# A change to a kernel

A Trainium2 kernel in raw Bass. Each change is traced through the code before it is run; then its result is given, and at the end why.

## The inputs

From the reference program:

~~~python
kernel_name = 'mk_seq_postln_d1_jaxref_r8_7db3f8'
_drawn_inputs = setup_inputs
def setup_inputs(seed: int=0):
    np.random.seed(seed)
    _w = jnp.asarray
    def _L0_attn_setup():
        import jax, jax.numpy as jnp
        import numpy as np
        N_HEADS = 16
        key = jax.random.key(seed)
        ks = jax.random.split(key, 8)
        B, T, D = (2, 256, 128)
        hd, rank = (D // N_HEADS, 32)
        std = 0.02
        inp = {'x': jax.random.normal(ks[0], (B, T, D), jnp.float32), 'Wq': jax.random.normal(ks[1], (D, D), jnp.float32) * std, 'bq': jnp.zeros((D,), jnp.float32), 'Wk': jax.random.normal(ks[2], (D, D), jnp.float32) * std, 'bk': jnp.zeros((D,), jnp.float32), 'Wv': jax.random.normal(ks[3], (D, D), jnp.float32) * std, 'bv': jnp.zeros((D,), jnp.float32), 'Wo': jax.random.normal(ks[4], (D, D), jnp.float32) * std, 'bo': jnp.zeros((D,), jnp.float32), 'U': jnp.linalg.qr(jax.random.normal(ks[5], (hd, rank), jnp.float32))[0], 'V': jnp.linalg.qr(jax.random.normal(ks[6], (hd, rank), jnp.float32))[0]}
        return inp
    _L0_attn_in = _L0_attn_setup()
    def _L0_ffn_setup():
        import jax, jax.numpy as jnp
        import numpy as np
        D_MODEL = 128
        NUM_EXPERTS = 8
        HIDDEN = 512
        TOP_K = 2
        key = jax.random.key(seed)
        ks = jax.random.split(key, 6)
        x = jax.random.normal(ks[0], (2, 128, D_MODEL), dtype=jnp.float32)
        gate_w = jax.random.normal(ks[1], (NUM_EXPERTS, D_MODEL), dtype=jnp.float32) * (1.0 / np.sqrt(D_MODEL))
        w1 = jax.random.normal(ks[2], (NUM_EXPERTS, HIDDEN, D_MODEL), dtype=jnp.float32) * (1.0 / np.sqrt(D_MODEL))
        b1 = jax.random.normal(ks[3], (NUM_EXPERTS, HIDDEN), dtype=jnp.float32) * 0.01
        w2 = jax.random.normal(ks[4], (NUM_EXPERTS, D_MODEL, HIDDEN), dtype=jnp.float32) * (1.0 / np.sqrt(HIDDEN))
        b2 = jax.random.normal(ks[5], (NUM_EXPERTS, D_MODEL), dtype=jnp.float32) * 0.01
        return {'x': x, 'gate_w': gate_w, 'w1': w1, 'b1': b1, 'w2': w2, 'b2': b2}
    _L0_ffn_in = _L0_ffn_setup()
    _d = {'L0_attn_x': _L0_attn_in['x'], 'L0_attn_Wq': _L0_attn_in['Wq'], 'L0_attn_bq': _L0_attn_in['bq'], 'L0_attn_Wk': _L0_attn_in['Wk'], 'L0_attn_bk': _L0_attn_in['bk'], 'L0_attn_Wv': _L0_attn_in['Wv'], 'L0_attn_bv': _L0_attn_in['bv'], 'L0_attn_Wo': _L0_attn_in['Wo'], 'L0_attn_bo': _L0_attn_in['bo'], 'L0_attn_U': _L0_attn_in['U'], 'L0_attn_V': _L0_attn_in['V'], 'L0_ffn_gate_w': _L0_ffn_in['gate_w'], 'L0_ffn_w1': _L0_ffn_in['w1'], 'L0_ffn_b1': _L0_ffn_in['b1'], 'L0_ffn_w2': _L0_ffn_in['w2'], 'L0_ffn_b2': _L0_ffn_in['b2']}
    _x0 = _d['L0_attn_x']
    _d['L0_attn_x'] = jax.random.normal(jax.random.fold_in(jax.random.key(seed), 1), (16, 512, 128), dtype=_x0.dtype)
    del _x0
    return _d
def setup_inputs(seed=0):
    import zlib
    import numpy as np
    out = dict(_drawn_inputs(seed))
    spreads = {'L0_attn_bq': (0.0, 0.8),
     'L0_attn_bk': (0.0, 0.8),
     'L0_attn_bv': (0.0, 0.1),
     'L0_attn_bo': (0.0, 0.1)}
    factors = {'L0_attn_Wq': 8.0,
     'L0_attn_Wk': 8.0,
     'L0_attn_Wv': 3.771,
     'L0_ffn_b1': 8.0,
     'L0_ffn_b2': 8.0}
    for name, (base, spread) in spreads.items():
        noise = np.random.default_rng([zlib.crc32(name.encode()), seed]).standard_normal(out[name].shape)
        drawn = base * np.exp(spread * noise) if base else spread * noise
        out[name] = jnp.asarray(drawn.astype(out[name].dtype))
    for name, factor in factors.items():
        out[name] = (out[name] * factor).astype(out[name].dtype)
    return out
~~~

## The kernel

This version passes the check below. Parts that the changes do not touch are left out, as marked.

~~~python
import concourse.bass as bass
from concourse import mybir
import struct
from contextlib import ExitStack
B, T, D = 16, 512, 128
H, R = 16, 8
E, HID = 8, 512
P = 128
QT = T // P
HB = HID // P
EPS = 1e-5
HG = 4
UNITS = H * QT
# ... lines 14 to 16 left out
MAX_ROW = 96
STACK = MAX_ROW + 3
P_RING = 16
AV_LAG = 7
CAP = B * T + P
TILES = 2 * B * T // P + E
ROW = D + 2
TOP_STEPS = 19
V_COLS = R + 1
Q_RUNS = ((0, 0, 3), (3, 0, 2), (5, 0, 1))
K_RUNS = ((0, 0, 3), (3, 1, 2), (5, 2, 1))
def av_schedule():
    at = {}
    for j in range(UNITS // 4):
        for half, off in enumerate((0, 2) if j % QT else (1, 3)):
            last, slot = divmod(4 * j + AV_LAG + off, UNITS)
            at.setdefault(slot, []).append((j, half, bool(last)))
# ... lines 34 to 50 left out
def is_first(b):
    return isinstance(b.i, int) and b.c == -2
def wait(engine, sem, value):
    if isinstance(value, int) and value <= 0:
        return
    engine.wait_ge(sem, value)
def build_layer(nc, x, wq, bq, wk, bk, wv, bv, wo, bo, u, v, gate_w, w1, b1, w2, b2, out):
# ... lines 58 to 64 left out
    x1_d = nc.dram_tensor("x1_d", (B * T, D), fp32, kind="Internal").ap()
    routed_d = nc.dram_tensor("routed_d", (E * CAP + P, ROW), fp32, kind="Internal").ap()
    y_d = nc.dram_tensor("y_d", (2 * B * T, D), fp32, kind="Internal").ap()
    i32 = mybir.dt.int32
    top = ExitStack()
    def sem(name):
        return top.enter_context(nc.semaphore(name))
    with top:
        def sb(name, shape, dt=fp32):
            return top.enter_context(nc.sbuf_tensor(name, shape, dt))
# ... lines 75 to 88 left out
        tile_no = sb("tile_no", [1, TILES])
        next_row_i = sb("next_row_i", [1, E], i32)
        tile_expert = sb("tile_expert", [1, TILES], i32)
        tile_row = sb("tile_row", [1, TILES], i32)
        W1, W2, B1, B2 = slice(0, HID), slice(HID, 2 * HID), slice(2 * HID, 2 * HID + HB), slice(2 * HID + HB, 2 * HID + HB + D)
        experts = sb("experts", [P, E, B2.stop])
        att = ExitStack()
        with att:
            def asb(name, shape, dt=fp32):
                return att.enter_context(nc.sbuf_tensor(name, shape, dt))
# ... lines 99 to 102 left out
            x_in = [asb(f"x_in{n}", [P, QT, D]) for n in range(2)]
            x_res = [asb(f"x_res{n}", [P, QT, D]) for n in range(2)]
            x_bo = asb("x_bo", [P, QT, D])
# ... lines 106 to 121 left out
            res = asb("res", [P, QT, D])
# ... lines 123 to 130 left out
            before = asb("before", [P, P], bf16)
# ... lines 132 to 154 left out
            b1_n = asb("b1_n", [E * HB, P])
            w1_n = probs[:, 0:P_RING // 2, :].rearrange("p n (h d) -> p (n h) d", d=D)
            w2_n = probs[:, P_RING // 2:P_RING, :]
            tile_no_i = asb("tile_no_i", [1, TILES], i32)
# ... lines 159 to 164 left out
            past, past_jump = (probs[0:1, n:n + 4, :].rearrange("p n t -> p (n t)")[:, 0:TILES * E].rearrange("p (t e) -> p t e", e=E) for n in (0, 4))
            table_f = asb("table_f", [1, 3, TILES])
# ... lines 167 to 177 left out
            st_ps = [att.enter_context(nc.psum_tensor(f"st_ps{n}", [P, T], fp32)) for n in range(2)]
            sm_ps = [att.enter_context(nc.psum_tensor(f"sm_ps{n}", [P, 2, T], fp32)) for n in range(2)]
            av_ps = att.enter_context(nc.psum_tensor("av_ps", [P, T], fp32))
            misc_ps = att.enter_context(nc.psum_tensor("misc_ps", [P, T], fp32))
# ... lines 182 to 196 left out
            with nc.Block() as block:
                @block.sync
                def _(sp):
# ... lines 200 to 205 left out
                    sp.dma_start(bo_b[:, :], bo.rearrange("(a n) -> a n", a=1).to_broadcast([P, D])).then_inc(bo_loaded, 16)
# ... lines 207 to 215 left out
                def _(pool):
# ... lines 217 to 246 left out
                    nc.gpsimd.iota(tile_no_i[:, :], pattern=[[1, TILES]], base=0, channel_multiplier=0).then_inc(place_ready, 1)
                @block.tensor
                def _(pe):
                    pe.wait_ge(const_ready, 3)
                    pe.wait_ge(vu_loaded, 32)
                    for n in range(2):
                        last = nc.tensor.matmul(misc_ps[:, n * R:(n + 1) * R], rep[:, :, :].rearrange("p h d -> p (h d)"),
                                                vu[:, n, :], start=True, stop=True)
                    last.then_inc(pe_setup, 1)
# ... lines 256 to 259 left out
                    nc.tensor.transpose(st_ps[1][:, E:E + E * HB], b1_n[:, :], ident[0:E * HB, 0:E * HB])
# ... lines 261 to 275 left out
                def _(dve):
# ... lines 277 to 280 left out
                    mask_h = head_mask[:, :].unsqueeze(1).to_broadcast([P, R, H])
                    mask_r = head_mask[:, :].unsqueeze(2).to_broadcast([P, H, R])
                    nc.vector.tensor_tensor(v_rh[:, :, :], vu_rep[:, 0, :].unsqueeze(2).to_broadcast([P, R, H]), mask_h, ALU.mult).then_inc(dve_setup, 1)
                    nc.vector.tensor_tensor(v_hr[:, :, :], vu_rep[:, 0, :].unsqueeze(1).to_broadcast([P, H, R]), mask_r, ALU.mult).then_inc(dve_setup, 1)
                    nc.vector.tensor_tensor(u_hr[:, :, :], vu_rep[:, 1, :].unsqueeze(1).to_broadcast([P, H, R]), mask_r, ALU.mult).then_inc(dve_setup, 1)
                    dve.wait_ge(b_loaded, 48)
                    nc.vector.tensor_copy(bv_wide[:, :], bcols[:, 2:3].to_broadcast([P, P])).then_inc(dve_setup, 1)
# ... lines 288 to 290 left out
                    nc.vector.tensor_copy(experts[:, :, B1], st_ps[1][:, E:E + E * HB].rearrange("p (e h) -> p e h", h=HB)).then_inc(dve_setup, 1)
# ... lines 292 to 307 left out
            names = ("xt_done q_done k_done v_done maxt_done yt_done ynt_done wo_done st_done sm_done av_done "
                     "xt_sb q_sb k_sb ynt_sb y_ready exp_done "
# ... lines 310 to 347 left out
            with nc.Block() as block:
                @block.tensor
                def _(pe):
                    def body(b, cur, nxt, proj, prev, prev2):
                        n1, n2, p1, p2 = b + 1, b + 2, b + -1, b + -2
                        def misc(s):
# ... lines 354 to 358 left out
                            if s == 7 and proj:
# ... lines 360 to 362 left out
                                for t in range(QT):
                                    last = nc.tensor.transpose(misc_ps[:, t * P:(t + 1) * P], x_in[n2.parity][:, t, :], ident[:, :])
                                last.then_inc(S["xt_done"], 1)
                            if s == 10 and proj:
                                pe.wait_ge(S["xt_sb"], n2.count(1, 1))
# ... lines 368 to 376 left out
                            if s == 19 and prev:
                                pe.wait_ge(S["yn_sb"], p1.count(HG, 4))
                                for t in range(QT):
                                    last = nc.tensor.transpose(misc_ps[:, t * P:(t + 1) * P], y_norm[:, t, :, :].rearrange("p h r -> p (h r)"), ident[:, :])
                                last.then_inc(S["ynt_done"], 1)
                            if s == 22 and prev:
                                pe.wait_ge(S["ynt_sb"], p1.count(1, 1))
                                for t in range(QT):
                                    last = nc.tensor.matmul(misc_ps[:, t * P:(t + 1) * P], y_t[:, t * P:(t + 1) * P], wo_t[:, :], start=True, stop=True)
                                last.then_inc(S["wo_done"], 1)
                            if s == 25 and prev2:
# ... lines 388 to 390 left out
                                for t in range(QT + 1):
                                    for k in range(t):
                                        last = nc.tensor.matmul(misc_ps[:, t * E:(t + 1) * E], ones[:, :], chosen_any[p2.parity][:, k, :],
# ... lines 394 to 397 left out
                                last.then_inc(S["rank_done"], 1)
# ... lines 399 to 403 left out
                            if s == 33 and nxt:
                                wait(pe, S["yn_sb"], b.count(HG, 1) if cur else 0)
                                wait(pe, S["k_sb"], n2.count(1, 1) if proj else 0)
                                wait(pe, S["xt_sb"], n1.count(1, 1))
                                for t in range(QT):
                                    last = nc.tensor.matmul(misc_ps[:, t * P:(t + 1) * P], x_t[n1.parity][:, t * P:(t + 1) * P], wv_t[:, :], start=True, stop=True)
                                last.then_inc(S["v_done"], 1)
# ... lines 411 to 418 left out
                            if s == 47 and prev:
# ... lines 420 to 422 left out
                                for t in range(QT):
                                    last = nc.tensor.transpose(misc_ps[:, t * P:(t + 1) * P], rows[p1.parity][0][:, t, 0:D], ident[:, :])
                                last.then_inc(S["x1t_done"], 1)
                            if s == 51 and prev:
                                pe.wait_ge(S["x1t_sb"], p1.count(1, 1))
                                for t in range(QT):
                                    last = nc.tensor.matmul(misc_ps[:, t * E:(t + 1) * E], x1_t[:, t * P:(t + 1) * P], gate_t[:, :], start=True, stop=True)
                                last.then_inc(S["logits_done"], 1)
# ... lines 431 to 434 left out
                        def y_transpose(n, hg):
                            pe.wait_ge(S["y_ready"], n.count(HG, hg + 1))
                            for t in range(QT):
                                last = nc.tensor.transpose(misc_ps[:, t * P:(t + 1) * P], y_sb[hg % 2][:, t * P:(t + 1) * P], ident[:, :])
                            last.then_inc(S["yt_done"], 1)
                        def av(n, j, half):
# ... lines 441 to 448 left out
                            for g in range(HG):
                                last = nc.tensor.matmul(av_ps[32 * g:32 * g + V_COLS, queries], v_one[n.parity][:, kb, HG * hg + g, :],
                                                        probs[:, (4 * j + g) % P_RING, queries], start=(kb == 0 and half == 0), stop=(kb == QT - 1 and half == 1),
                                                        tile_position=(0, 32 * g))
                            if half == 1:
                                last.then_inc(S["av_done"], 1)
                        idle_scores = nxt and not cur
                        if not idle_scores and isinstance(b.i, int) and b.c == 0:
                            pe.wait_ge(experts_copied, 2 * E)
                        def transpose_expert(e):
# ... lines 459 to 461 left out
                            for h in range(HB):
                                nc.tensor.transpose(st_ps[0][:, h * P:(h + 1) * P], w1_n[:, e * HB + h, :], ident[:, :])
                                last = nc.tensor.transpose(st_ps[1][:, h * P:(h + 1) * P], w2_n[:, e, h * P:(h + 1) * P], ident[:, :])
                            last.then_inc(experts_ps, 1)
                        for s in range(UNITS):
# ... lines 467 to 477 left out
                            if nxt:
# ... lines 479 to 483 left out
                                last = nc.tensor.matmul(sm_ps[(s // 2) % 2][:, s % 2, :], q_stack[n1.parity][0:MAX_ROW, h, g * P:(g + 1) * P],
                                                        k_stack[n1.parity][0:MAX_ROW, h, :], start=True, stop=True)
                                if s % 2 == 1:
                                    last.then_inc(S["sm_done"], 1)
# ... lines 488 to 492 left out
                def _(act):
                    def body(b, cur, nxt, proj, prev, prev2):
# ... lines 495 to 499 left out
                        def copy_expert(e):
                            act.wait_ge(experts_ps, e + 1)
                            nc.scalar.activation(experts[:, e, W1], st_ps[0][:, :], ACT.Copy).then_inc(experts_copied, 1)
                            nc.scalar.activation(experts[:, e, W2], st_ps[1][:, :], ACT.Copy).then_inc(experts_copied, 1)
                        for s in range(UNITS):
# ... lines 505 to 508 left out
                            if s == 8 and proj:
                                act.wait_ge(S["xt_done"], n2.count(1, 1))
                                wait(act, S["v_done"], b.count(1, 1))
                                nc.scalar.activation(x_t[n2.parity][:, :], misc_ps[:, :], ACT.Copy).then_inc(S["xt_sb"], 1)
# ... lines 513 to 524 left out
                            if s == 60 and prev:
                                act.wait_ge(S["x1_ready"], p1.count(QT, QT))
                                nc.scalar.activation(rows[p1.parity][1][:, :, 0:D], rows[p1.parity][0][:, :, 0:D], ACT.Copy).then_inc(S["copied"], 1)
# ... lines 528 to 543 left out
                def _(dve):
                    def body(b, cur, nxt, proj, prev, prev2):
# ... lines 546 to 550 left out
                        def y_normalise(n, hg):
# ... lines 552 to 556 left out
                            nc.vector.tensor_tensor(y_norm[:, :, HG * hg:HG * hg + HG, :], ps[:, :, :, 0:R],
                                                    inv_sum[:, hg, :, :].unsqueeze(3).to_broadcast([P, QT, HG, R]), ALU.mult).then_inc(S["yn_sb"], 1)
# ... lines 559 to 569 left out
                        def scale_out(n):
# ... lines 571 to 573 left out
                            for t in range(QT):
                                nc.vector.tensor_scalar(rows[n.parity][0][:, t, 0:D], res[:, t, :], mean_var[:, t, 0:1], rstd[:, t:t + 1],
                                                        ALU.subtract, ALU.mult).then_inc(S["x1_ready"], 1)
                        def choose(n, k):
                            lg = misc_ps[:, 0:QT * E].rearrange("p (t e) -> p t e", e=E)
                            wide = lambda t: t[:, :].unsqueeze(2).to_broadcast([P, QT, E])
# ... lines 580 to 614 left out
                            elif k in (18, 19):
                                step = nc.vector.tensor_tensor(rw[k - 18][:, :, D], best[k - 18][:, :], pair_inv[:, :], ALU.mult)
# ... lines 617 to 621 left out
                        def route(n, k):
# ... lines 623 to 630 left out
                            if k == 0:
                                step = nc.vector.tensor_tensor(slot[:, :, :], before_tile, next_row[:, :].unsqueeze(1).to_broadcast([P, QT, E]), ALU.add)
# ... lines 633 to 640 left out
                            elif k == 7:
                                for w in range(2):
                                    step = nc.vector.tensor_copy(rw[w][:, :, D + 1].bitcast(i32), place_f[:, w, :])
# ... lines 644 to 650 left out
                        for s in range(UNITS):
# ... lines 652 to 670 left out
                            if s == 34 and nxt:
                                dve.wait_ge(S["v_done"], n1.count(1, 1))
                                wait(dve, S["av_done"], b.count(16, 0))
                                nc.vector.tensor_tensor(v_one[n1.parity][:, :, :, 0:R], misc_ps[:, :].rearrange("p (t h r) -> p t h r", t=QT, h=H),
                                                        bv_b[:, :].rearrange("p (h r) -> p h r", h=H).unsqueeze(1).to_broadcast([P, QT, H, R]),
# ... lines 676 to 708 left out
                    step(8, nc.vector.tensor_tensor(past[:, :, :], last_tile[:, :].unsqueeze(1).to_broadcast([1, TILES, E]),
                                                    tile_no[:, :].unsqueeze(2).to_broadcast([1, TILES, E]), ALU.is_le))
                    step(9, nc.vector.tensor_reduce(table_f[:, 0, :], past[:, :, :], AX.X, ALU.add))
                    step(10, nc.vector.tensor_scalar(tile_expert[:, :], table_f[:, 0, :], float(E - 1), None, ALU.min))
                    step(11, nc.vector.tensor_tensor(past_jump[:, :, :], past[:, :, :], jump[:, :].unsqueeze(1).to_broadcast([1, TILES, E]), ALU.mult))
# ... lines 714 to 717 left out
                def _(pool):
                    def body(b, cur, nxt, proj, prev, prev2):
# ... lines 720 to 728 left out
                        if prev:
                            pool.wait_ge(xres_loaded[p1.parity], p1.count_parity(16, 16))
                            wait(pool, S["res_ready"], p1.count(1, 0))
                            nc.gpsimd.tensor_tensor(x_bo[:, :, :], x_res[p1.parity][:, :, :], bo_b[:, :].unsqueeze(1).to_broadcast([P, QT, D]),
# ... lines 733 to 749 left out
                        if prev2:
                            for w in range(2):
                                for t in range(QT):
                                    nc.gpsimd.indirect_dma_start(
                                        routed_d, bass.IndirectOffsetOnAxis(ap=slot_i[p2.parity][:, w, t:t + 1], axis=0),
                                        rows[p2.parity][w][:, t, :], None).then_inc(scattered[p2.parity], 16)
                    for k, (clear, n) in enumerate(((clear_q, 0), (ones_k, 0), (clear_q, 1), (ones_k, 1))):
                        clear(nc.gpsimd, n).then_inc(cleared_pool, 1)
                        pool.wait_ge(cleared_pool, k + 1)
                    schedule(pool, body)
                @block.sync
                def _(sp):
                    def body(b, cur, nxt, proj, prev, prev2):
                        n1, n2, p1, p2 = b + 1, b + 2, b + -1, b + -2
                        row_of = {n: sp.snap(n.row()) if not isinstance(n.i, int) else n.row() for n in (n2, b, p1)}
                        def tokens(dram, n):
                            return dram[bass.ds(row_of[n], T), :].rearrange("(t p) d -> p t d", p=P)
                        def max_rows(n, half):
                            sp.wait_ge(S["maxsplit_done"], n.count(2, half + 1))
                            for part in range(3):
                                sp.dma_start(q_stack[n.parity][MAX_ROW + part:MAX_ROW + part + 1, half * H // 2:(half + 1) * H // 2, :].rearrange("a h (t p) -> a (h t) p", p=P),
                                             max_parts[half][:, part, :]).then_inc(maxrow_loaded[half], 16)
                        def stacks(n, hg):
                            heads = slice(HG * hg, HG * hg + HG)
                            for slot, part, count in K_RUNS:
                                source = k_parts_d[n.parity][part * R:(part + 1) * R, heads, :].rearrange("(c r) h t -> c r h t", c=1)
                                sp.dma_start(k_stack[n.parity][slot * R:(slot + count) * R, heads, :],
                                             source.to_broadcast([count, R, HG, T])).then_inc(stack_loaded[hg], 16)
                            for slot, part, count in Q_RUNS:
                                sp.dma_start(q_stack[n.parity][slot * R:(slot + count) * R, heads, :],
                                             q_parts_d[n.parity][part * R:(part + count) * R, heads, :]).then_inc(stack_loaded[hg], 16)
                        if is_first(b):
                            sp.wait_ge(cleared, 1)
                            sp.wait_ge(cleared_pool, 2)
                        if is_first(p1):
                            sp.wait_ge(cleared, 2)
                            sp.wait_ge(cleared_pool, 4)
                        if proj and not is_first(b) and not is_first(p1):
                            wait(sp, S["xt_done"], b.count(1, 1))
                            sp.dma_start(x_in[n2.parity][:, :, :], tokens(x_rows, n2)).then_inc(x_loaded[n2.parity], 16)
                        if nxt:
                            wait(sp, S["sm_done"], b.count(32, 32))
                            stacks(n1, HG - 1)
                        if cur:
                            wait(sp, S["xbo_ready"], p1.count(1, 0))
                            sp.dma_start(x_res[b.parity][:, :, :], tokens(x_rows, b)).then_inc(xres_loaded[b.parity], 16)
                            max_rows(b, 1)
                        if proj:
                            for parts_d, parts, done in ((q_parts_d, q_parts, 1), (k_parts_d, k_parts, 2)):
                                sp.wait_ge(S["split_done"], n2.count(2, done))
                                sp.dma_start(parts_d[n2.parity].rearrange("(s r) h t -> s (r h) t", r=R).rearrange("s p t -> p s t"),
                                             parts[:, :, :]).then_inc(S["parts_stored"], 16)
                        if prev:
                            sp.wait_ge(S["x1_ready"], p1.count(QT, QT))
                            sp.dma_start(tokens(x1_d, p1), rows[p1.parity][0][:, :, 0:D]).then_inc(x1_stored[p1.parity], 16)
                        if nxt:
                            max_rows(n1, 0)
                        if proj:
                            sp.wait_ge(S["parts_stored"], n2.count(32, 32))
                            stacks(n2, 0)
                            stacks(n2, 1)
                            wait(sp, S["sm_done"], n1.count(32, 24))
                            stacks(n2, 2)
                        if is_first(b):
                            sp.dma_start(w1_n, w1.rearrange("e (h p) d -> p (e h) d", p=P)).then_inc(experts_loaded, 16)
                            sp.dma_start(w2_n, w2.rearrange("e d h -> d e h")).then_inc(experts_loaded, 16)
                            sp.dma_start(experts[:, :, B2], b2.rearrange("(a e) d -> a e d", a=1).to_broadcast([P, E, D])).then_inc(b2_loaded, 16)
                    schedule(sp, body)
                    sp.wait_ge(b2_loaded, 16)
                    sp.wait_ge(table_step, 1)
                    for e in range(E):
                        end = sp.value_load(next_row_i[0:1, e:e + 1], min_val=e * CAP, max_val=e * CAP + B * T)
                        sp.dma_start(routed_d[bass.ds(end, P), :], pad_rows[:, :]).then_inc(pads_stored, 16)
                    sp.wait_ge(pads_stored, 16 + 16 * E)
                    for n in range(2):
                        sp.wait_ge(x1_stored[n], 16 * (B // 2))
                        sp.wait_ge(scattered[n], B // 2 * 8 * 16)
        moe, fin = ExitStack(), ExitStack()
        x1_sb = fin.enter_context(nc.sbuf_tensor("x1_sb", [P, B, QT, D], fp32))
        x1_back = sem("x1_back")
        with moe:
# ... lines 831 to 839 stand in the diff
            y_out = [msb(f"y_out{n}", [P, D]) for n in range(RING)]
            up_ps = [moe.enter_context(nc.psum_tensor(f"up_ps{n}", [P, HID], fp32)) for n in range(4)]
            down_ps = [moe.enter_context(nc.psum_tensor(f"down_ps{n}", [P, D], fp32)) for n in range(2)]
            xt_ps = [moe.enter_context(nc.psum_tensor(f"xt_ps{n}", [P, P], fp32)) for n in range(2)]
            names = "xt_done xt_out w_copied up_done biased relu_out down_done y_bias_done y_done"
            M = {n: sem("moe_" + n) for n in names.split()}
            rows_loaded = [sem(f"rows_loaded{n}") for n in range(RING)]
            y_scattered = [sem(f"y_scattered{n}") for n in range(RING)]
            def loop_tiles(engine, step):
                for u in range(RING):
                    step(0, u)
                with engine.Fori(1, TILES // RING - 1) as i:
                    for u in range(RING):
                        step(i, u)
                for u in range(RING):
                    step(TILES // RING - 1, u)
            def before_last(i, u):
                return (i, u - 2) if u >= 2 else (i - 1, u + RING - 2)
            with nc.Block() as block:
                @block.sync
                def _(sp):
                    def load(i, u):
                        row = sp.value_load(tile_row[0:1, bass.ds(i * RING + u, 1)], min_val=0, max_val=E * CAP)
                        wait(sp, y_scattered[u], i * 16)
                        sp.dma_start(x_rows_sb[u][:, :], routed_d[bass.ds(row, P), :]).then_inc(rows_loaded[u], 16)
                        if isinstance(i, int) and i:
                            per_tile = B // RING
                            for b in range(u * per_tile, (u + 1) * per_tile):
                                sp.dma_start(x1_sb[:, b, :, :], x1_d[b * T:(b + 1) * T, :].rearrange("(t p) d -> p t d", p=P)).then_inc(x1_back, 16)
                    loop_tiles(sp, load)
                    for n in range(RING):
                        sp.wait_ge(y_scattered[n], 16 * (TILES // RING))
                @block.tensor
# ... lines 873 to 894 stand in the diff
                        pi, pu = before_last(i, u)
                        ni, nu = (i, u + 1) if u < RING - 1 else (i + 1, 0)
                        has_last = not (isinstance(i, int) and i == 0 and u < 2)
                        has_next = not (isinstance(i, int) and i == TILES // RING - 1 and u == RING - 1)
                        if has_next:
                            x_transpose(ni, nu)
                        up(i, u)
                        if has_last:
                            down(pi, pu)
# ... lines 904 to 935 stand in the diff
                        ni, nu = (i, u + 1) if u < RING - 1 else (i + 1, 0)
                        has_last = not (isinstance(i, int) and i == 0 and u < 2)
                        has_next = not (isinstance(i, int) and i == TILES // RING - 1 and u == RING - 1)
# ... lines 939 to 947 stand in the diff
                    x_out(0, 0)
                    loop_tiles(dve, step)
                    for u in (RING - 2, RING - 1):
                        y(TILES // RING - 1, u)
                @block.gpsimd
                def _(pool):
                    def weight(i, u):
                        pool.wait_ge(M["y_bias_done"], i * RING + (u + 1))
                        wait(pool, y_scattered[u], i * 16)
                        wait(pool, M["y_done"], i * RING + u)
                        nc.gpsimd.tensor_tensor(y_out[u][:, :], y_bias[u % 2][:, :], x_rows_sb[u][:, D:D + 1].to_broadcast([P, D]),
                                                ALU.mult).then_inc(M["y_done"], 1)
                    def scatter(u):
                        nc.gpsimd.indirect_dma_start(y_d, bass.IndirectOffsetOnAxis(ap=x_rows_sb[u][:, D + 1:D + 2].bitcast(i32), axis=0),
                                                     y_out[u][:, :], None, bounds_check=2 * B * T - 1, oob_is_err=False).then_inc(y_scattered[u], 16)
                    def step(i, u):
                        weight(i, u)
                        if not (isinstance(i, int) and i == 0 and u == 0):
                            scatter((u - 1) % RING)
                    loop_tiles(pool, step)
                    pool.wait_ge(M["y_done"], TILES)
                    scatter(RING - 1)
        with fin:
            def fsb(name, shape, dt=fp32):
                return fin.enter_context(nc.sbuf_tensor(name, shape, dt))
            y_in = [[fsb(f"y_in{n}_{w}", [P, QT, D]) for w in range(2)] for n in range(4)]
            f_sum = [fsb(f"f_sum{n}", [P, QT, D]) for n in range(2)]
            f_res = [fsb(f"f_res{n}", [P, QT, D]) for n in range(4)]
            f_stats = fsb("f_stats", [P, QT, 6])
            f_mv = [fsb(f"f_mv{n}", [P, QT, 2]) for n in range(2)]
            f_ve = [fsb(f"f_ve{n}", [P, QT]) for n in range(2)]
            f_rstd = [fsb(f"f_rstd{n}", [P, QT]) for n in range(2)]
            f_shift = [fsb(f"f_shift{n}", [P, QT]) for n in range(2)]
            f_out = [fsb(f"f_out{n}", [P, QT, D]) for n in range(4)]
            F = {n: sem("fin_" + n) for n in "sum res stats mv ve rstd shift out".split()}
            f_loaded = [sem(f"f_loaded{n}") for n in range(4)]
            f_stored = [sem(f"f_stored{n}") for n in range(4)]
            def loop_batches(engine, step):
                for u in range(4):
                    step(0, u)
                with engine.Fori(1, B // 4 - 1) as i:
                    for u in range(4):
                        step(i, u)
                for u in range(4):
                    step(B // 4 - 1, u)
            def last_batch(i, u):
                if u:
                    return i, u - 1
                return None if isinstance(i, int) and i == 0 else (i - 1, 3)
            def batch_rows(dram, first, engine):
                if not isinstance(first, int):
                    first = engine.snap(first)
                return dram[bass.ds(first, T), :].rearrange("(t p) d -> p t d", p=P)
            with nc.Block() as block:
                @block.sync
                def _(sp):
                    def load(i, u):
                        sources = [batch_rows(y_d, (i * 4 + u) * T + w * B * T, sp) for w in range(2)]
                        wait(sp, F["sum"], i * 4 + (u - 3))
                        for w in range(2):
                            sp.dma_start(y_in[u][w][:, :, :], sources[w]).then_inc(f_loaded[u], 16)
                    loop_batches(sp, load)
                @block.gpsimd
                def _(pool):
                    def rstd_of(i, u):
                        pool.wait_ge(F["mv"], (i * 4 + (u + 1)) * QT)
                        nc.gpsimd.tensor_tensor(f_ve[u % 2][:, :], f_mv[u % 2][:, :, 1], eps_t[:, :], ALU.add).then_inc(F["ve"], 1)
                        pool.wait_ge(F["ve"], i * 4 + (u + 1))
                        wait(pool, F["out"], (i * 4 + (u - 1)) * QT)
                        nc.gpsimd.tensor_tensor(f_rstd[u % 2][:, :], f_ve[u % 2][:, :], neg_half[:, :], ALU.pow).then_inc(F["rstd"], 1)
                    def step(i, u):
                        pool.wait_ge(f_loaded[u], i * 32 + 32)
                        wait(pool, F["res"], i * 4 + (u - 1))
                        nc.gpsimd.tensor_tensor(f_sum[u % 2][:, :, :], y_in[u][0][:, :, :], y_in[u][1][:, :, :], ALU.add).then_inc(F["sum"], 1)
                        if last_batch(i, u):
                            rstd_of(*last_batch(i, u))
                    loop_batches(pool, step)
                    rstd_of(B // 4 - 1, 3)
                @block.vector
                def _(dve):
# ... lines 1028 to 1033 left out
                    def step(i, u):
                        dve.wait_ge(F["sum"], i * 4 + (u + 1))
                        wait(dve, F["out"], (i * 4 + (u - 3)) * QT)
                        rows = x1_sb[:, bass.ds(i * 4 + u, 1), :, :].rearrange("p b t d -> p (b t) d")
# ... lines 1038 to 1072 left out
def kernel(**inputs):
# ... lines 1074 to 1082 left out
    args.append(nc.dram_tensor("out", (B, T, D), mybir.dt.float32, kind="ExternalOutput").ap())
    build_layer(nc, *args)
    return run_bass_kernel_spmd(nc, [arrays], core_ids=[0]).results[0]["out"]
~~~

## The check

Each version is built for the chip and then run in the instruction-level simulator with its race detector on. The run must end, and the outputs must be finite and agree with the reference within bounds. A version can fail by a data race, a semaphore race, a deadlock, NaN or inf, wrong values, a read of memory that it has not written, or a refusal by the build. The simulator fills memory that was never written with NaN and refuses most reads of bytes that still belong to an earlier tile. The race detector takes semaphore waits and drains, with what follows from them, as order. Queue order serves between TensorE's matmuls and transposes, except in the row-tile case below; on another engine it does not order a compute instruction's write after an earlier compute instruction's read, whatever the distance. It also counts as data races, when nothing orders them, two engines on one PSUM bank and 32-partition quadrant, reads included; two matmuls from different row tiles of one tiling mode into one bank and quadrant; and two Pool instructions in which different Q7 cores both read or both write the same 16 partitions, the cores being counted from each operand's start partition. A wait on an engine's compute instruction covers its earlier compute instructions. Most reads of SBUF or PSUM bytes last written under another tensor's name are refused, padding included.

## Change 1, to the kernel above

~~~diff
--- before.py
+++ after.py
@@ -831,9 +831,10 @@
             def msb(name, shape, dt=fp32):
                 return moe.enter_context(nc.sbuf_tensor(name, shape, dt))
             RING = 8
+            W_AHEAD = 3
             x_rows_sb = [msb(f"x_rows_sb{n}", [P, ROW]) for n in range(RING)]
             xt_sb = [msb(f"xt_sb{n}", [P, P]) for n in range(2)]
-            w_cur = [msb(f"w_cur{n}", [P, B2.stop]) for n in range(4)]
+            w_cur = [msb(f"w_cur{n}", [P, B2.stop]) for n in range(RING)]
             hidden = [msb(f"hidden{n}", [P, HB, P]) for n in range(4)]
             hidden_r = [msb(f"hidden_r{n}", [P, HB, P]) for n in range(4)]
             y_bias = [msb(f"y_bias{n}", [P, D]) for n in range(2)]
@@ -873,22 +874,20 @@
                 def _(pe):
                     def x_transpose(i, u):
                         pe.wait_ge(rows_loaded[u], i * 16 + 16)
-                        wait(pe, M["xt_out"], i * RING + (u - 1))
                         nc.tensor.transpose(xt_ps[u % 2][:, :], x_rows_sb[u][:, 0:D], ident[:, :]).then_inc(M["xt_done"], 1)
                     def up(i, u):
                         pe.wait_ge(M["xt_out"], i * RING + (u + 1))
-                        pe.wait_ge(M["w_copied"], i * RING + (u + 1))
-                        wait(pe, M["biased"], i * RING + (u - 3))
+                        if isinstance(i, int) and i == 0 and u < W_AHEAD:
+                            pe.wait_ge(M["w_copied"], u + 1)
                         for h in range(HB):
-                            last = nc.tensor.matmul(up_ps[u % 4][:, h * P:(h + 1) * P], w_cur[u % 4][:, h * P:(h + 1) * P], xt_sb[u % 2][:, :],
+                            last = nc.tensor.matmul(up_ps[u % 4][:, h * P:(h + 1) * P], w_cur[u][:, h * P:(h + 1) * P], xt_sb[u % 2][:, :],
                                                     start=True, stop=True)
                         last.then_inc(M["up_done"], 1)
                     def down(i, u):
                         pe.wait_ge(M["relu_out"], i * RING + (u + 1))
-                        wait(pe, M["y_bias_done"], i * RING + (u - 1))
                         for h in range(HB):
                             last = nc.tensor.matmul(down_ps[u % 2][:, :], hidden_r[u % 4][:, h, :],
-                                                    w_cur[u % 4][:, HID + h * D:HID + (h + 1) * D],
+                                                    w_cur[u][:, HID + h * D:HID + (h + 1) * D],
                                                     start=(h == 0), stop=(h == HB - 1))
                         last.then_inc(M["down_done"], 1)
                     def step(i, u):
@@ -904,32 +903,32 @@
                     x_transpose(0, 0)
                     loop_tiles(pe, step)
                     for u in (RING - 2, RING - 1):
+                        pe.wait_ge(M["y_bias_done"], TILES - RING + u - 1)
                         down(TILES // RING - 1, u)
                 @block.scalar
                 def _(act):
                     def copy_w(i, u):
                         e = act.value_load(tile_expert[0:1, bass.ds(i * RING + u, 1)], min_val=0, max_val=E - 1)
-                        wait(act, M["y_bias_done"], i * RING + (u - 3))
-                        nc.scalar.activation(w_cur[u % 4][:, :], experts[:, bass.ds(e, 1), :].rearrange("p a h -> p (a h)"),
+                        wait(act, M["y_bias_done"], i * RING + (u - 7))
+                        nc.scalar.activation(w_cur[u][:, :], experts[:, bass.ds(e, 1), :].rearrange("p a h -> p (a h)"),
                                              ACT.Copy).then_inc(M["w_copied"], 1)
                     def step(i, u):
-                        if not (isinstance(i, int) and i == TILES // RING - 1 and u == RING - 1):
-                            copy_w(*((i, u + 1) if u < RING - 1 else (i + 1, 0)))
+                        if not (isinstance(i, int) and i == TILES // RING - 1 and u + W_AHEAD >= RING):
+                            copy_w(*((i, u + W_AHEAD) if u + W_AHEAD < RING else (i + 1, u + W_AHEAD - RING)))
                         act.wait_ge(M["biased"], i * RING + (u + 1))
-                        wait(act, M["down_done"], i * RING + (u - 3))
                         nc.scalar.activation(hidden_r[u % 4][:, :, :], hidden[u % 4][:, :, :], ACT.Relu).then_inc(M["relu_out"], 1)
-                    copy_w(0, 0)
+                    for u in range(W_AHEAD):
+                        copy_w(0, u)
                     loop_tiles(act, step)
                 @block.vector
                 def _(dve):
                     def x_out(i, u):
                         dve.wait_ge(M["xt_done"], i * RING + (u + 1))
-                        wait(dve, M["up_done"], i * RING + (u - 1))
                         nc.vector.tensor_copy(xt_sb[u % 2][:, :], xt_ps[u % 2][:, :]).then_inc(M["xt_out"], 1)
                     def y(i, u):
                         dve.wait_ge(M["down_done"], i * RING + (u + 1))
                         wait(dve, M["y_done"], i * RING + (u - 1))
-                        nc.vector.tensor_tensor(y_bias[u % 2][:, :], down_ps[u % 2][:, :], w_cur[u % 4][:, B2],
+                        nc.vector.tensor_tensor(y_bias[u % 2][:, :], down_ps[u % 2][:, :], w_cur[u][:, B2],
                                                 ALU.add).then_inc(M["y_bias_done"], 1)
                     def step(i, u):
                         pi, pu = before_last(i, u)
@@ -939,9 +938,8 @@
                         if has_next:
                             x_out(ni, nu)
                         dve.wait_ge(M["up_done"], i * RING + (u + 1))
-                        wait(dve, M["relu_out"], i * RING + (u - 3))
                         nc.vector.tensor_tensor(hidden[u % 4][:, :, :], up_ps[u % 4][:, :].rearrange("p (h t) -> p h t", t=P),
-                                                w_cur[u % 4][:, B1].unsqueeze(2).to_broadcast([P, HB, P]),
+                                                w_cur[u][:, B1].unsqueeze(2).to_broadcast([P, HB, P]),
                                                 ALU.add).then_inc(M["biased"], 1)
                         if has_last:
                             y(pi, pu)
~~~

### Trace

1. The hunks in order, with t = 8i+u as tile number, TILES = 136, 17 trips of RING = 8.
   - Allocation: `W_AHEAD = 3`; `w_cur` grows from 4 to 8 slots of 1156 fp32 (4624 B).
   - PE `x_transpose`: the `xt_out` wait is removed (bank `xt_ps[u % 2]`).
   - PE `up`: the `w_copied` wait stays only for t = 0, 1, 2; the `biased` wait is removed; `w_cur[u]` is read (bank `up_ps[u % 4]`).
   - PE `down`: the `y_bias_done` wait is removed (`down_ps[u % 2]`); two explicit waits come before the final `down` calls.
   - ACT `copy_w`: slot u, wait value u-7, issued three tiles ahead; relu loses its `down_done` wait (`hidden_r[u % 4]`).
   - DVE: `x_out` loses its `up_done` wait (`xt_sb[u % 2]`); the bias add loses its `relu_out` wait (`hidden[u % 4]`); both weight reads use `w_cur[u]`.

2. Per-engine order in step t.
   - PE: transpose(t+1), up(t), down(t-2).
   - ACT: copy(t+3), relu(t).
   - DVE: x_out(t+1), add(t), y(t-2).
   - PE starts with transpose(0), DVE with x_out(0), ACT with copies 0, 1, 2.

3. Space. The growth is 4 x 4624 = 18496 B per partition. The large printed tensors live in this phase are `experts` 36992, `x1_sb` 32768, `x_rows_sb` 4160, `xt_sb` 1024, `w_cur` 36992, `hidden` and `hidden_r` 16384, `y_bias` 1024, `y_out` 4096, about 133 KB (133440 B). The Trainium skill's SBUF page gives about 208 KiB usable. Some long-lived tensors are in lines left out, so no exact total forms, but roughly 79,000 B remain for them and the small printed tables.

4. Does transpose(t+1) overwrite `xt_ps` before x_out(t-1) has read it? PE has already run up(t-1), whose `pe.wait_ge(M["xt_out"], i * RING + (u + 1))` asks for t. That count means x_out(t-1) is done. At t = 1, transpose(2) follows up(0), which needed xt_out 1, so x_out(0) is done. The kept line carries the order.

5. Is `w_cur[t%8]` written before up(t) when t >= 3? Step t-1 on PE ended with down(t-3), which waits for relu_out >= t-2, that is relu(t-3). ACT step t-3 issues copy(t) and then relu(t-3), and a wait on an engine's compute instruction covers its earlier compute instructions.
   - First case, t = 3: step 2 is the first with `has_last`, so down(0) waits relu_out >= 1; ACT step 0 issued copy(3) before relu(0).
   - Middle, t = 64: down(61) waits relu_out 62; copy(64) came before relu(61).
   - Last, t = 135: down(132) waits relu_out 133; copy(135) came in ACT step 132.
   - t = 0, 1, 2 have explicit waits of 1, 2, 3.
   No tile is left uncovered.

6. Does up(t) overwrite `up_ps[t%4]` while add(t-4) reads it? The same relu(t-3) needed `biased` >= t-2, which is past add(t-4). DVE's reads of that bank are finished when PE returns.

7. Does down(s-2) in step s overwrite `down_ps` before y(s-4)? The `up(s)` just before it waited xt_out >= s+1, so x_out(s) is done. DVE issues x_out(s) in step s-1, after y(s-4) at the end of step s-2. For s = 4, x_out(4) comes in DVE step 3, after y(0) in step 2. For s = 135, x_out(135) sits in step 134, after y(131) in step 133, and down(133) needs exactly y(131).

8. The tail has no `up` to supply that cover. For u = 6 the added wait is 136-8+6-1 = 133, so y(132) is done before down(134). For u = 7 it is 134, so y(133) is done before down(135). DVE runs y(132) and y(133) in steps 134 and 135, which need only add(134), add(135), down(132), down(133) and pool results. All of these come earlier, so neither wait blocks itself.

9. Does x_out(t+1) overwrite `xt_sb` under up(t-1)? DVE step t-1 held `dve.wait_ge(M["up_done"], ...)` with value t, so up(t-1) is complete. The write-after-write with x_out(t-1) is ordered too, since up(t-1) itself waited for it. x_out(1) in step 0 touches a slot with no earlier reader.

10. Does add(t) overwrite `hidden[t%4]` while relu(t-4) reads? DVE step t-1 ran y(t-3), which waited down_done >= t-2; down(t-3) needed relu(t-3), which follows relu(t-4) on ACT. At t = 4, y(1) brings relu(1) and thus relu(0). The read of `w_cur[u][:, B1]` follows up_done(t), which already implies copy(t).

11. Does relu(t) overwrite `hidden_r[t%4]` while down(t-4) reads? `act.wait_ge(M["biased"], ...)` asks for t+1; add(t) follows y(t-3), and y(t-3) waited for down(t-3), later than down(t-4) on PE. The earlier relu(t-4) is ordered through down as well.

12. `copy_w` for tile c overwrites slot c%8, last used by tile c-8. Its wait is c-7, so y(c-8) is done. y(c-8) waited for down(c-8), which needed relu, add and up of that tile: every reader is finished. For c < 8 the integer value is at most 0 and is skipped, on fresh slots. For c = 8, made as (1, 0) in step (0, 5), the value is 1, so y(0). In the dynamic trip i = 15, u = 5 gives (16, 0), value 121. In trip 16 only u = 0..4 copy, tiles 131..135. The prologue makes 3, so 3 + 133 = 136 copies, each once.

13. Cycles? ACT step t waits in copy(t+3) for y(t-5), which is in DVE step t-3. That needs up(t-3), relu and down of t-5, and pool's y_done t-6, all before relu(t). PE step t needs relu(t-2), and relu(t) needs add(t), which needs up(t). Dependencies always point backwards.

14. PSUM banks. `up_ps` fills four whole banks. down(t-2) and x_out(t+1) were not ordered in the passing version either, and it passes, so `xt_ps` and `down_ps` must lie in different banks; their allocation is untouched. `y_bias` is still guarded by `wait(dve, M["y_done"], ...)`. Each row buffer reload still waits for its scatter, which follows y(t) and thus transpose(t).

15. Weighing: every removed wait follows from a kept one, and arithmetic and data are unchanged. The riskiest access is the read of `w_cur[u]` in up(t) for t >= 3. It is closed by `pe.wait_ge(M["relu_out"], i * RING + (u + 1))` in the preceding down, because copy(t) precedes relu(t-3) on ACT. A remaining small risk is the unprinted share of SBUF. The forecast is a pass.

Verdict before the run: it passes the check (chance of passing: 94 in 100).

### Result

The version passed the check.

## Why change 1 passed

A near version failed with a data race:

~~~text
PsumBankConflict: PSUM bank conflict (core 0): PE WRITE(down_ps0) and the earlier DVE READ(down_ps0) both use PSUM bank 4, partitions 0-31, and nothing orders them: the earlier instruction is DVE instruction #1832 and engine PE is only synchronized with DVE instructions through #1831.
Prior Instruction I-10783 : DVE TensorTensor wait:S[moe_y_done]>=131 out=[dt.float32@y_bias0_set:[[128, 128], [1, 128]]] in=[dt.float32@down_ps0_set:[[128, 128], [1, 128]], dt.float32@w_cur4_set+1028:[[1156, 128], [1, 128]]] op=AluOpType.add  update:S[moe_y_bias_done]++1
[cut]
~~~

From that version to this one:

~~~diff
--- before.py
+++ after.py
@@ -904,4 +904,5 @@
                     loop_tiles(pe, step)
                     for u in (RING - 2, RING - 1):
+                        pe.wait_ge(M["y_bias_done"], TILES - RING + u - 1)
                         down(TILES // RING - 1, u)
                 @block.scalar
~~~

The weakest place is the tail of PE. Inside the loop `down(s-2)` reuses the bank that y(s-4) read, and the `up(s)` just before it waits for `M["xt_out"]` at s+1. DVE issues x_out(s) after y(s-4), so that wait covers the read. After the loop the last two `down` calls have no `up` in front.

Their `M["relu_out"]` waits reach DVE through the bias adds. The near version lacks the tail wait and fails there: the DVE read waits for `moe_y_done` >= 131 and uses `w_cur4` and `y_bias0`, which is y(132). PE is ordered only through #1831, likely add(134), and y(132) is #1832. The added line waits for 136-8+6-1 = 133, so y(132) is complete, and for 134 before down(135), so y(133) is. In the kernel before the change, `down` carried the same counts in its own `y_bias_done` wait.

The deciding rule is in the check and the message: two engines on one PSUM bank and quadrant must be ordered. The Trainium skill's PSUM page says the same of the chip. The other removed waits, and this one inside the loop, are implied by kept ones.

The trace in hindsight. The forecast was right. Steps 7 and 8 decided it: step 7 finds the cover that `up` supplies inside the loop, and step 8 sees that the tail lacks it and counts 133 and 134. The near version's message confirms that gap. Step 15 overstates when it says that every removed wait follows from a kept one: for the last two `down` calls the removed `y_bias_done` wait follows from no kept wait, as step 8 had seen, and the near version fails there. Recounted: 133440 B in step 3, copies 3 + 133 = 136 in step 12, value 121 for tile 128. Step 3 rests partly on left-out allocations, and step 14 infers separate banks for `xt_ps` and `down_ps` from the passing kernel. The pass settles the space doubt, and shows no conflict between those banks in the simulator.

To carry over. When a wait is dropped because a neighbouring instruction's wait implies it, check the prologue and the tail of the unrolled loop, where that neighbour may be missing, and count which instruction the remaining waits really reach.
